# A change to a kernel

A Trainium2 kernel in raw Bass. Each change is traced through the code before it is run; then its result is given, and at the end why.

## The inputs

From the reference program:

~~~python
kernel_name = 'mk_lm_tower_d1_tok_ids768_r4_bd8a55'
~~~

The reference program's inputs, by name, type and shape:

~~~text
x: int32 [16, 128]
itok_BS_0_15: int32 [16, 128]
itok_BS_0_3: int32 [16, 128]
itok_BS_0_9999: int32 [16, 128]
itok_BS_0_2047: int32 [16, 128]
fside_BS_age_tau: float32 [16, 128]
fside_BS_delays_tau: float32 [16, 128]
L0_tok_word_table: float32 [8000, 192]
L0_tok_modalities_table: float32 [16, 192]
L0_tok_seg_table: float32 [4, 192]
L0_tok_npi_table: float32 [2500, 192]
L0_tok_posi_table: float32 [512, 192]
L0_tok_age_w: float32 [1, 191]
L0_tok_age_b: float32 [191]
L0_tok_age_w0: float32 [1, 1]
L0_tok_age_b0: float32 [1]
L0_tok_delay_w: float32 [1, 191]
L0_tok_delay_b: float32 [191]
L0_tok_delay_w0: float32 [1, 1]
L0_tok_delay_b0: float32 [1]
L0_tok_ln_gamma: float32 [192]
L0_tok_ln_beta: float32 [192]
L0_attn_qkv_w: float32 [576, 192]
L0_attn_qkv_b: float32 [576]
L0_attn_proj_w: float32 [192, 192]
L0_attn_proj_b: float32 [192]
L0_attn_q_norm_w: float32 [16]
L0_attn_k_norm_w: float32 [16]
L0_ffn_ln_w: float32 [192]
L0_ffn_w_router: float32 [192, 16]
L0_ffn_wi: float32 [16, 192, 768]
L0_ffn_wo: float32 [16, 768, 192]
~~~

## The kernel

This version passes the check below. Parts that the changes do not touch are left out, as marked.

~~~python
from contextlib import ExitStack
import concourse.bass as bass
from concourse import mybir
F32 = mybir.dt.float32
BF16 = mybir.dt.bfloat16
I32 = mybir.dt.int32
U32 = mybir.dt.uint32
ALU = mybir.AluOpType
ACT = mybir.ActivationFunctionType
AX = mybir.AxisListType.X
P = 128
NSEQ = 16
D = 192
HALF = D // 2
HEADS = 12
HD = D // HEADS
GROUPS = 3
CHUNKS = HEADS // GROUPS
HPAD = 32
NE = 16
# ... lines 21 to 24 left out
BT = P // 2
# ... lines 26 to 29 left out
WI_COLS = FF + WI2
WO_COLS = FC * D
WCOL = WI_COLS + WO_COLS
REST = (slice(D2, P), slice(0, D2))
REST_D = (slice(P, D), slice(0, D2))
GW = GROUPS * HPAD
MODAL_V, SEG_V, WORD_V, NPI_V, POS_V = 16, 4, 8000, 2500, 512
T2V = D - 1
NPAIR = NSEQ // 2
NBLK = NSEQ * P // BT + NE
NTILE = NBLK // 2
ROW = 2 * D + 1
BIG = float(1 << 20)
# ... lines 43 to 56 stand in the diff
    with ctx:
        def sb(name, shape, dt=F32):
            return ctx.enter_context(nc.sbuf_tensor(name, shape, dt))
        sems = {}
        def sem(name):
            if name not in sems:
                sems[name] = ctx.enter_context(nc.semaphore("s_" + name))
            return sems[name]
        weights = sb("weights", [P, NE * WCOL])
        w_by_expert = weights[:, :].rearrange("p (e c) -> p e c", e=NE)
        shared = sb("shared", [P, SHARED])
        def carver(ap, start, end):
            at = [start]
            def carve(cols):
                a = at[0]
                at[0] += cols
# ... lines 73 to 83 stand in the diff
        qk_pad = [arena(2 * HEADS * HPAD) for _ in range(2)]
        kT = [arena(CHUNKS * P) for _ in range(2)]
        qT = [arena(CHUNKS * P) for _ in range(2)]
        arena(WCOL_SPARE)
        v_aug = [arena(HEADS * HPAD) for _ in range(2)]
        h_all = arena(NSEQ * D)
# ... lines 90 to 96 stand in the diff
        share_a(4 * WCOL - 4992 - HEADS * HPAD)
        row = [share_a(ROW) for _ in range(2)]
        h1 = [share_a(D) for _ in range(2)]
        x2 = [share_a(D) for _ in range(2)]
        o_sb = [share_a(D) for _ in range(2)]
        hid = share_b(FF)
        hidT = share_b(FC * P)
        res = [share_b(D) for _ in range(2)]
        gT = share_b(2 * P)
        grow = [share_b(ROW) for _ in range(4)]
        ident = sb("ident", [P, P])
        identb = sb("identb", [P, 3, P], BF16)
# ... lines 109 to 118 stand in the diff
        wrapped = shared[:, 2 * D + 5 * NSEQ:2 * D + 10 * NSEQ].rearrange("p (k n) -> p k n", k=5)
        qk_norm = sb("qk_norm", [GW, 2])
        qk_scale = sb("qk_scale", [GW, 1])
        mhalf = sb("mhalf", [P, 2])
        expert_iota = sb("expert_iota", [P, NE])
        token_iota = sb("token_iota", [P, NSEQ])
        pair_small = sb("small", [P, 2, 160])
        small = [pair_small[:, u, :] for u in range(2)]
# ... lines 127 to 142 stand in the diff
        blk_col = sb("blk_col", [P, NTILE], I32)
        blk_entry = sb("blk_entry", [P, NTILE], I32)
        blk_token = sb("blk_token", [P, NTILE], I32)
        half_pos = sb("half_pos", [P, 1])
        low_half = sb("low_half", [P, 1])
        oidx = [sb(f"oidx{u}", [P, 1], I32) for u in range(2)]
        psum = [ctx.enter_context(nc.psum_tensor(f"psum{u}", [P, 4, 512], F32)) for u in range(2)]
        psum_s = [psum[u][:, 0:3, :] for u in range(2)]
        psum_m = [psum[u][:, 3, :] for u in range(2)]
        def cols(tile, start, n):
            return tile[:, start:start + n]
        def both(start):
            return pair_small[:, :, start]
        STATS, MV, RSTD1, MV2, RSTD2, MV3, RSTD3, SSQ, RSTDN = 0, 8, 10, 12, 14, 16, 18, 20, 22
        NMR1, NMR2, NMR3, STATS3, RSUM, TOP, NEGTOP, EXPS, ZSUM, ONEH, SCR = 24, 25, 26, 28, 72, 84, 92, 93, 109, 110, 126
        TOPF, PRIO, BASE, KEEP, DEST, SPLITNO = 144, 145, 146, 147, 148, 149
        pair_dram = nc.dram_tensor("pair_rows", [MODAL_V * SEG_V, D], F32).ap()
        rows = nc.dram_tensor("token_rows", [NSEQ * P, ROW], F32).ap()
        lists = nc.dram_tensor("expert_lists", [BT * NLISTS, 1], I32).ap()
        def freed(eng, semaphore, value):
            if not isinstance(value, int) or value > 0:
                eng.wait_ge(semaphore, value)
        def seqs(i):
            return [(u, 2 * i + u) for u in range(2)]
# ... lines 167 to 177 stand in the diff
        N_CONST = 6
        LG = 0
        block = ctx.enter_context(nc.Block())
        @block.sync
        def _(sp):
            def load(name, dst, src):
                sp.dma_start(dst, src).then_inc(sem(name), 16)
# ... lines 185 to 191 stand in the diff
            load("const", wqkv[0:HALF, 0, :], t["qkv_wT"][0:HALF, :])
            load("const", wqkv[0:HALF + 1, 1, :], t["qkv_wT"][HALF:D + 1, :])
            load("const", wproj[0:HALF, 0, :], t["proj_wT"][0:HALF, :])
            load("const", wproj[0:HALF + 1, 1, :], t["proj_wT"][HALF:D + 1, :])
            load("const", wrout[:, :, :], t["w_router"].rearrange("(k p) f -> p k f", p=HALF))
            load("const", qk_norm[:, :], t["qk_norm"])
            sp.wait_ge(sem("zeroed"), 1)
            load("lists0", lists.rearrange("(p q) o -> p (q o)", p=P), no_token)
            def load_expert(e):
                loaded = sem(f"weights{e}")
                for b in range(2):
                    f = slice(b * WI2, (b + 1) * WI2)
                    sp.dma_start(w_by_expert[:, e, f], t["wi"][e][b * D2:b * D2 + P, f]).then_inc(loaded, 16)
# ... lines 205 to 208 left out
            def load_expert_at(e):
                at = e * WCOL
                for b in range(2):
                    f = slice(b * WI2, (b + 1) * WI2)
                    sp.dma_start(weights[:, bass.ds(at + b * WI2, WI2)],
                                 t["wi"][bass.ds(e, 1), b * D2:b * D2 + P, f].rearrange("o p f -> p (o f)")).then_inc(sem("weights"), 16)
                    sp.dma_start(weights[REST[b], bass.ds(at + FF, WI2)],
                                 t["wi"][bass.ds(e, 1), REST_D[b], f].rearrange("o p f -> p (o f)")).then_inc(sem("weights"), 16)
                sp.dma_start(weights[:, bass.ds(at + WI_COLS, WO_COLS)].rearrange("p (k f) -> p k f", k=FC),
                             t["wo"][bass.ds(e, 1), :, :].rearrange("o (k p) f -> p (o k) f", p=P)).then_inc(sem("weights"), 16)
            def store_and_load(i, experts):
                for u, n in seqs(i):
                    sp.wait_ge(sem("out0"), n + 1)
                    sp.dma_start(out[bass.ds(n * P, P), :], x2[u]).then_inc(sem("out_plain"), 16)
                    sp.dma_start(rows[bass.ds(n * P, P), :], row[u]).then_inc(sem("out_plain"), 16)
                for e in experts:
                    load_expert_at(e)
            sp.wait_ge(sem("xn"), 2)
            for e in range(EARLY):
# ... lines 228 to 234 stand in the diff
            for e in range(ARENA_FIRST + 1, NE - 2):
                load_expert(e)
            sp.wait_ge(sem("p_logit"), NSEQ)
            load_expert(NE - 2)
            load_expert(NE - 1)
            sp.wait_ge(sem("out_plain"), 32 * (NSEQ - 2))
            sp.wait_ge(sem("rows_last"), 32)
            sp.wait_ge(sem("out_last"), 32)
            sp.wait_ge(sem("scattered0"), 16 * (NTILE // 2))
# ... lines 244 to 258 stand in the diff
            nc.gpsimd.affine_select(out=ident[:, :], in_=ident[:, :], compare_op=ALU.not_equal, fill=1.0,
                                    base=0, pattern=[[-1, P]], channel_multiplier=1).then_inc(sem("ident"), 1)
            nc.gpsimd.affine_select(out=identb[:, 2, :], in_=identb[:, 2, :], compare_op=ALU.is_equal, fill=0.0,
                                    base=0, pattern=[[-1, P]], channel_multiplier=1).then_inc(sem("ident"), 1)
            nc.gpsimd.affine_select(out=identb[:, 0, :], in_=identb[:, 0, :], compare_op=ALU.is_ge, fill=0.0,
                                    base=0, pattern=[[1, P]], channel_multiplier=-1).then_inc(sem("ident"), 1)
            nc.gpsimd.memset(mhalf[:, :], -0.5).then_inc(sem("g"), 1)
            nc.gpsimd.iota(expert_iota[:, :], [[1, NE]], base=0, channel_multiplier=0,
                           allow_small_or_imprecise_dtypes=True).then_inc(sem("ident"), 1)
            nc.gpsimd.iota(token_iota[:, :], [[P, NSEQ]], base=0, channel_multiplier=1,
                           allow_small_or_imprecise_dtypes=True).then_inc(sem("ident"), 1)
            nc.gpsimd.iota(list_edge[:, :], [[BT, SPLIT]], base=BT, channel_multiplier=0,
                           allow_small_or_imprecise_dtypes=True).then_inc(sem("ident"), 1)
# ... lines 272 to 321 stand in the diff
                ).then_inc(sem("listed"), 16)
            def turn_pair(i):
                if live(i):
                    power(i, (MV3 + 1, RSTD3), "var3", "rstd3")
                    power(i, (SSQ, RSTDN), "ssq_e", "rstdn")
                    for u, n in seqs(i):
# ... lines 328 to 342 stand in the diff
                    enlist(i, 0)
                    enlist(i, 1)
                if live(i + 3):
# ... lines 346 to 352 stand in the diff
                G.indirect_dma_start(
                    out=blk_token[:, q:q + 1], out_offset=None, in_=lists,
                    in_offset=bass.IndirectOffsetOnAxis(ap=blk_entry[:, q:q + 1], axis=0),
                ).then_inc(sem(f"blk_token{q % 4}"), 16)
            def gather_rows(q):
                pool.wait_ge(sem(f"blk_token{q % 4}"), 16 * (q // 4 + 1))
                G.indirect_dma_start(
                    out=grow[q % 4], out_offset=None, in_=rows,
                    in_offset=bass.IndirectOffsetOnAxis(ap=blk_token[:, q:q + 1], axis=0),
# ... lines 362 to 370 left out
            pool.wait_ge(sem("out_plain"), 32 * (NSEQ - 2))
# ... lines 372 to 383 left out
                scatter(q)
        @block.scalar
        def _(act):
# ... lines 387 to 402 stand in the diff
                    freed(act, sem("p_xT"), 2 * i)
                    normalize(xn[u], h_all[:, bass.ds((n + 1) * D - D, D)], u, RSTD2, NMR2).then_inc(sem("xn"), 1)
            def turn_x(i, u):
                act.wait_ge(sem("p_xT"), 2 * i + u + 1)
                S.copy(xT[u][0:HALF, :], psum_s[u][0:HALF, 2, 0:2 * P]).then_inc(sem("xT"), 1)
            def squared(i, u):
                act.wait_ge(sem("p_qkv"), 2 * i + u + 1)
                freed(act, sem("ssqk0"), 2 * i)
                S.activation(squares[u], psum_s[u][:, 0, 0:2 * D], ACT.Square).then_inc(sem("sq"), 1)
            def values(i, u):
                n = 2 * i + u
                act.wait_ge(sem("p_qkv"), n + 1)
                freed(act, sem("p_pv"), n - 1 if not isinstance(i, int) or i else 0)
                S.copy(v_aug[u].rearrange("p (h d) -> p h d", d=HPAD)[:, :, 0:HD],
                       psum_s[u][:, 1, 0:D].rearrange("p (h d) -> p h d", d=HD)).then_inc(sem("v"), 1)
            def copy_pv(i, u):
                act.wait_ge(sem("p_pv"), 2 * i + u + 1)
                S.copy(pvT[u], psum_m[u][:, 0:HEADS * HPAD]).then_inc(sem("pvT"), 1)
# ... lines 421 to 432 left out
            def exp_logits(i):
                for u, n in seqs(i):
                    act.wait_ge(sem("negtop"), i + 1)
                    act.wait_ge(sem("topi"), n + 1)
                    S.activation(cols(small[u], EXPS, NE), psum_m[u][:, LG:LG + NE], ACT.Exp,
                                 bias=cols(small[u], NEGTOP, 1), accum_out=cols(small[u], ZSUM, 1)).then_inc(sem("zsum"), 1)
            def exp_scores(i, u):
                act.wait_ge(sem("p_sT"), 2 * i + u + 1)
                S.activation(probsT[u], psum_s[u].rearrange("p b c -> p (b c)"), ACT.Exp).then_inc(sem("probs"), 1)
            def turn_o(i, u):
                act.wait_ge(sem("p_oT"), 2 * i + u + 1)
                S.copy(oT[u][0:HALF, :], psum_m[u][0:HALF, 2 * P:4 * P]).then_inc(sem("oT"), 1)
            def third_norm(i):
                for u, n in seqs(i):
                    act.wait_ge(sem("nmr3"), i + 1)
                    freed(act, sem("out_plain"), 64 * i)
                    normalize(x2[u], h1[u], u, RSTD3, NMR3).then_inc(sem("x2"), 1)
            def row_square(i):
                for u, n in seqs(i):
                    act.wait_ge(sem("x2"), n + 1)
                    S.activation(o_sb[u], x2[u], ACT.Square, accum_out=cols(small[u], SSQ + 1, 1)).then_inc(sem("ssq"), 1)
# ... lines 454 to 470 stand in the diff
                    copy_pv(i, 1)
                    turn_o(i, 0)
                    turn_o(i, 1)
                if live(i + 1):
                    values(i + 1, 1)
                    if isinstance(i, int) and i == -1:
                        act.wait_ge(sem("qk_scale"), 1)
                    turn_qk(i + 1, 0)
                    turn_qk(i + 1, 1)
                if live(i + 2):
                    attn_in(i + 2)
                if live(i):
                    third_norm(i)
                    row_square(i)
                if live(i + 1):
                    turn_guard(i + 1, 0)
                    if isinstance(i, int) and i == -1:
                        act.wait_ge(sem("lists0"), 16)
                    exp_scores(i + 1, 0)
                    turn_guard(i + 1, 1)
                if live(i):
                    turn_n(i, 0)
                    turn_n(i, 1)
                if live(i + 2):
                    turn_x(i + 2, 0)
                if live(i + 1):
# ... lines 497 to 503 stand in the diff
                act.wait_ge(sem("b_gT"), q + 1)
                S.copy(gT, psum[0][:, 2, 0:2 * P]).then_inc(sem("gT"), 1)
            def relu(q):
                act.wait_ge(sem("b_hid"), q + 1)
                S.activation(hid.rearrange("p (b c) -> p b c", b=2), hid_ps, ACT.Relu).then_inc(sem("hid"), 1)
            def turn_hid(q):
                act.wait_ge(sem("b_hidT"), q + 1)
                S.copy(hidT, hidT_ps).then_inc(sem("hidT"), 1)
            for u, n in seqs(NPAIR - 1):
                act.wait_ge(sem("base"), n + 1)
                act.wait_ge(sem("normed"), n + 1)
                act.wait_ge(sem("rp"), n + 1)
# ... lines 516 to 528 left out
                    relu(q + 1)
        @block.vector
        def _(dve):
# ... lines 532 to 537 stand in the diff
                V.memset(v_aug[u].rearrange("p (h d) -> p h d", d=HPAD)[:, :, HD:HD + 1], 1.0).then_inc(sem("ones"), 1)
# ... lines 539 to 544 stand in the diff
                V.tensor_scalar(wrapped[:, k, :], rawid[:, k, :], 0.0, float(rows), ALU.is_lt, ALU.mult).then_inc(sem("wrap"), 1)
            for k, rows in tables:
                dve.wait_ge(sem("wrap"), k + 1)
                V.tensor_tensor(wrapped[:, k, :], wrapped[:, k, :], rawid[:, k, :], ALU.add).then_inc(sem("wrap"), 1)
            for k, rows in tables:
                dve.wait_ge(sem("wrap"), len(tables) + k + 1)
                V.tensor_scalar(wrapped[:, k, :], wrapped[:, k, :], 0.0, float(rows - 1), ALU.max, ALU.min).then_inc(sem("wrap"), 1)
            dve.wait_ge(sem("wrap"), 3 * len(tables))
            V.tensor_copy(ids[:, :, 0:3], wrapped[:, 0:3, :].rearrange("p k n -> p n k")).then_inc(sem("ids"), 1)
            V.scalar_tensor_tensor(ids[:, :, 3], wrapped[:, 3, :], float(SEG_V), wrapped[:, 4, :], ALU.mult, ALU.add).then_inc(sem("ids"), 1)
            dve.wait_ge(sem("pair_parts"), 32)
            V.tensor_tensor(pair_table[:, 0:D], pair_table[:, 0:D], pair_table[:, D:2 * D], ALU.add).then_inc(sem("pair_sum"), 1)
            for u in range(2):
# ... lines 558 to 603 stand in the diff
                    dve.wait_ge(sem("stats" + tag), n + 1)
                    V.bn_aggr(cols(small[u], mv_at, 2), cols(small[u], stats_at, 6)).then_inc(sem("mv" + tag), 1)
                v = both(mv_at + 1)
                dve.wait_ge(sem("mv" + tag), 2 * i + 2)
                V.tensor_scalar(v, v, eps, None, ALU.add).then_inc(sem(made), 1)
            def shift(i, mv_at, rstd_at, nmr_at, tag):
                dve.wait_ge(sem("rstd" + tag), i + 1)
                V.scalar_tensor_tensor(both(nmr_at), both(mv_at), -1.0, both(rstd_at),
# ... lines 612 to 628 stand in the diff
                    V.tensor_reduce(ms_qk[:, u, :], squares[u].rearrange("p (h d) -> p h d", d=HD), AX, ALU.add).then_inc(sem("ssqk0"), 1)
                v, y, w = (x[:, :, :].rearrange("p u h -> p (u h)") for x in (ms_qk, rs_qk, nr_qk))
                dve.wait_ge(sem("ssqk0"), 2 * i + 2)
                V.tensor_scalar(v, v, 1.0 / HD, RMS_EPS, ALU.mult, ALU.add).then_inc(sem("ssqk"), 1)
                dve.wait_ge(sem("ssqk"), i + 1)
                V.tensor_scalar(y.bitcast(I32), v.bitcast(I32), -0.5, RSQRT_BITS, ALU.mult, ALU.add).then_inc(sem("guess"), 1)
                dve.wait_ge(sem("guess"), i + 1)
                for k in range(3):
                    V.scalar_tensor_tensor(w, y, -0.5, y, ALU.mult, ALU.mult).then_inc(sem("newton"), 1)
                    dve.wait_ge(sem("newton"), 9 * i + 3 * k + 1)
                    V.tensor_tensor(w, w, v, ALU.mult).then_inc(sem("newton"), 1)
                    dve.wait_ge(sem("newton"), 9 * i + 3 * k + 2)
                    V.scalar_tensor_tensor(y, w, 1.5, y, ALU.add, ALU.mult).then_inc(sem("newton"), 1)
                    dve.wait_ge(sem("newton"), 9 * i + 3 * k + 3)
                for u, n in seqs(i):
                    V.tensor_tensor(qk_pad[u].rearrange("p (h d) -> p h d", d=HPAD)[:, :, 0:HD],
                                    psum_s[u][:, 0, 0:2 * D].rearrange("p (h d) -> p h d", d=HD),
                                    rs_qk[:, u, :].unsqueeze(2).broadcast_to([P, 2 * HEADS, HD]), ALU.mult).then_inc(sem("qk"), 1)
# ... lines 647 to 664 left out
                    freed(dve, sem("base"), 2 * i)
# ... lines 666 to 696 left out
            def place(i):
# ... lines 698 to 700 left out
                    V.reciprocal(row[u][:, 2 * D:2 * D + 1], cols(s, ZSUM, 1)).then_inc(sem("rp"), 1)
# ... lines 702 to 724 left out
                V.scalar_tensor_tensor(both(DEST), both(SPLITNO), 1.0 - BT * NLISTS, both(DEST), ALU.mult, ALU.add).then_inc(sem("dest3"), 1)
                dve.wait_ge(sem("dest3"), i + 1)
                V.scalar_tensor_tensor(both(DEST), both(TOPF), float(SPLIT), both(DEST), ALU.mult, ALU.add).then_inc(sem("dest4"), 1)
                dve.wait_ge(sem("dest4"), i + 1)
                dve.wait_ge(sem("tokcol"), 2 * i + 2)
                V.tensor_scalar(slots[:, :], both(DEST), float(NLISTS), None, ALU.subtract).then_inc(sem("dest"), 1)
            def turn_pair(i):
                if live(i):
                    residual(i)
                    variance(i, lambda u, n: h1[u], "h1", "var3", STATS3, MV3, NORM_EPS, "3")
                if live(i + 2):
                    shift(i + 2, MV2, RSTD2, NMR2, "2")
                if live(i):
                    shift(i, MV3, RSTD3, NMR3, "3")
                if live(i + 1):
                    if isinstance(i, int) and i == -1:
                        dve.wait_ge(sem("zeros"), 4)
                    guard(i + 1, 0)
                    guard(i + 1, 1)
# ... lines 744 to 761 stand in the diff
                        dve.wait_ge(sem("const"), 16 * N_CONST)
                        V.scalar_tensor_tensor(qk_scale[:, :], qk_norm[:, 0:1], HD ** -0.5, qk_norm[:, 1:2], ALU.mult, ALU.mult).then_inc(sem("qk_scale"), 1)
                        dve.wait_ge(sem("zeros"), 2)
                    head_norm(i + 2)
                if live(i + 1):
# ... lines 767 to 776 stand in the diff
                ins.then_inc(sem("plan"), 1)
                dve.wait_ge(sem("plan"), steps[0])
            dve.wait_ge(sem("total"), NSEQ + 1)
            dve.wait_ge(sem("halves"), 3)
            big, big2 = (shared[:, 4608 + 512 * k:4608 + 512 * k + NTILE * NE].rearrange("p (j e) -> p j e", e=NE) for k in range(2))
            nb, cum, ones = (cols(plan, a, NE) for a in (16, 32, 48))
# ... lines 783 to 823 left out
            dve.wait_ge(sem("weights"), 80 * ARENA_FIRST)
# ... lines 825 to 845 left out
        def _(pe):
            T = nc.tensor
# ... lines 848 to 864 left out
            def turn_qk(i, u):
                n = 2 * i + u
                pe.wait_ge(sem("qk"), n + 1)
                for c in range(CHUNKS):
                    last = T.transpose(psum_s[u][0:GW, 2, c * P:(c + 1) * P], k_pad(u)[:, c * GW:(c + 1) * GW], ident[:, :])
                last.then_inc(sem("p_kT"), 1)
                pe.wait_ge(sem("v"), n + 1)
                for c in range(CHUNKS):
                    last = T.transpose(psum_s[u][0:GW, 1, c * P:(c + 1) * P], qk_pad[u][:, c * GW:(c + 1) * GW], ident[:, :])
                last.then_inc(sem("p_qT0"), 1)
            def guard_scores(i, u):
# ... lines 876 to 878 left out
                for h in range(HEADS):
                    c, g = divmod(h, GROUPS)
                    rows_ = slice(g * HPAD, g * HPAD + HD)
                    last = T.matmul(psum_s[u][:, g, c * P:(c + 1) * P], qT[u][rows_, c * P:(c + 1) * P],
# ... lines 883 to 895 left out
            def subtract_guard(i, u):
                pe.wait_ge(sem("guardT"), 2 * i + u + 1)
                for h in range(HEADS):
                    c, g = divmod(h, GROUPS)
                    at, rows_ = g * HPAD + c, slice(g * HPAD, g * HPAD + CHUNKS)
                    last = T.matmul(psum_s[u][:, g, c * P:(c + 1) * P], identb[rows_, 2, at:at + 1].broadcast_to([CHUNKS, P]),
                                    guardT[u][rows_, :], start=False, stop=c == CHUNKS - 1)
                last.then_inc(sem("p_sT"), 1)
            def attend(i, u):
                pe.wait_ge(sem("probs"), 2 * i + u + 1)
                freed(pe, sem("total"), 2 * i + 1 if not isinstance(i, int) or i else 0)
                for h in range(HEADS):
                    c, g = divmod(h, P // HPAD)
                    at = (h % GROUPS * CHUNKS + h // GROUPS) * P
                    last = T.matmul(psum_m[u][g * HPAD:(g + 1) * HPAD, c * P:(c + 1) * P], v_aug[u][:, h * HPAD:(h + 1) * HPAD],
                                    probsT[u][:, at:at + P], start=True, stop=True)
                last.then_inc(sem("p_pv"), 1)
            def turn_pv(i, u):
                pe.wait_ge(sem("pvT"), 2 * i + u + 1)
                for c in range(HEADS * HPAD // P):
                    last = T.transpose(psum_m[u][:, c * P:(c + 1) * P], pvT[u][:, c * P:(c + 1) * P], ident[:, :])
# ... lines 917 to 939 left out
            def turn_pair(i):
                if live(i):
                    attend(i, 0)
                    attend(i, 1)
                    turn_pv(i, 0)
                    turn_pv(i, 1)
                if live(i + 1):
                    turn_qk(i + 1, 0)
                if live(i):
                    turn_o(i, 0)
                    turn_o(i, 1)
                    project(i, 0)
                    project(i, 1)
                if live(i + 1):
                    turn_qk(i + 1, 1)
                    guard_scores(i + 1, 0)
                    guard_scores(i + 1, 1)
                    turn_guard(i + 1, 0)
                    scores_T(i + 1, 0)
                    subtract_guard(i + 1, 0)
                    turn_guard(i + 1, 1)
                    scores_T(i + 1, 1)
                if live(i):
                    turn_n(i, 0)
                    turn_n(i, 1)
                if live(i + 2):
                    turn_x(i + 2, 0)
                if live(i + 1):
                    subtract_guard(i + 1, 1)
                if live(i):
                    logits(i, 0)
                    logits(i, 1)
                if live(i + 2):
                    qkv(i + 2, 0)
                    turn_x(i + 2, 1)
                if live(i):
                    places(i, 0)
# ... lines 977 to 983 stand in the diff
            hid_ps = psum[0][:, 0:2, 0:WI2]
            hidT_ps = psum[1][:, 0:2, :].rearrange("p b c -> p (b c)")[:, 0:FC * P]
            def turn_rows(q):
                pe.wait_ge(sem(f"rows{q % 4}"), 16 * (q // 4 + 1))
                g, to = grow[q % 4], psum[0][:, 2, :]
                T.transpose(to[:, 0:P], g[:, 0:P], ident[:, :])
                T.transpose(to[:, P:2 * P], g[:, D2:D], ident[:, :]).then_inc(sem("b_gT"), 1)
            def hidden(q):
# ... lines 992 to 997 left out
                for b in range(2):
                    for k in range(2):
                        at = (1 - b) * P + k * BT
                        last = T.matmul(hid_ps[k * BT:(k + 1) * BT, b, :], gT[REST[b], at:at + BT],
                                        w_now[q % 2][k][REST[b], FF:WI_COLS], start=False, stop=True)
                last.then_inc(sem("b_hid"), 1)
            def turn_hid(q):
                pe.wait_ge(sem("hid"), q + 1)
                for c in range(FC):
                    last = T.transpose(hidT_ps[:, c * P:(c + 1) * P], hid[:, c * P:(c + 1) * P], ident[:, :])
                last.then_inc(sem("b_hidT"), 1)
            def output(q):
# ... lines 1010 to 1012 left out
                for c in range(FC):
                    for k in range(2):
                        last = T.matmul(psum[q % 2][k * BT:(k + 1) * BT, 3, 0:D], hidT[:, c * P + k * BT:c * P + (k + 1) * BT],
                                        w_now[q % 2][k][:, WI_COLS + c * D:WI_COLS + (c + 1) * D], start=c == 0, stop=c == FC - 1)
                last.then_inc(sem("b_y"), 1)
# ... lines 1018 to 1026 left out
def kernel(**inputs):
    import numpy as np
    import concourse.bacc as bacc
    from concourse.bass_utils import run_bass_kernel_spmd
    a = {k: np.asarray(v) for k, v in inputs.items()}
    tok = "L0_tok_"
    ids = [a["x"], a["itok_BS_0_9999"], a["itok_BS_0_2047"], a["itok_BS_0_15"], a["itok_BS_0_3"]]
# ... lines 1034 to 1050 stand in the diff
        "w_router": a["L0_ffn_w_router"],
        "wi": a["L0_ffn_wi"],
        "wo": a["L0_ffn_wo"],
    }
    arrays = {"in_" + k: np.ascontiguousarray(v) for k, v in arrays.items()}
# ... lines 1056 to 1062 left out
~~~

## The check

Each version is built for the chip and then run in the instruction-level simulator with its race detector on. The run must end, and the outputs must be finite and agree with the reference within bounds. A version can fail by a data race, a semaphore race, a deadlock, NaN or inf, wrong values, a read of memory that it has not written, or a refusal by the build. The simulator fills memory that was never written with NaN and refuses most reads of bytes that still belong to an earlier tile.

## Change 1, to the kernel above

~~~diff
--- before.py
+++ after.py
@@ -43,14 +43,12 @@
 RSQRT_BITS = 1597463007.0
 ROUND = 12582912.0
 TWO_PI = 6.283185307179586
-TWO_PI_HI = 6.28125
-TWO_PI_LO = TWO_PI - TWO_PI_HI
-PI_BELOW = 3.1415925
+TWO_PI_BELOW = 6.283185
+WAVE = 4
 LN_EPS, NORM_EPS, RMS_EPS = 1e-12, 1e-5, 1e-6
 SHARED = 13188
 ARENA_FIRST = 9
-WCOL_SPARE = 3072
-ARENA_SPARE = 384
+WCOL_SPARE = 3968
 def tower_kernel(nc, t, out):
     assert NBLK == 48 and NTILE == 24
     ctx = ExitStack()
@@ -73,11 +71,10 @@
                 assert at[0] <= end, (at[0], end)
                 return ap[:, a:a + cols]
             return carve
-        arena = carver(weights, ARENA_FIRST * WCOL + ARENA_SPARE, NE * WCOL)
+        arena = carver(weights, ARENA_FIRST * WCOL, NE * WCOL)
         share_a = carver(shared, 0, SHARED)
         share_b = carver(shared, 0, SHARED)
-        terms = [arena(6 * D) for _ in range(2)]
-        turns = [arena(2 * D) for _ in range(2)]
+        tau_rows = arena(WCOL)[0:4, 0:NSEQ * P]
         xn = [arena(D) for _ in range(2)]
         xT = [arena(2 * P) for _ in range(2)]
         squares = [arena(2 * D) for _ in range(2)]
@@ -90,7 +87,9 @@
         oT = [arena(2 * P) for _ in range(2)]
         pvT = [share_a(HEADS * HPAD) for _ in range(2)]
         nT = oT
-        probsT = [share_a(HEADS * P) for _ in range(2)]
+        probs_pair = share_a(2 * HEADS * P)
+        probsT = [probs_pair[:, u * HEADS * P:(u + 1) * HEADS * P] for u in range(2)]
+        waves = [x.rearrange("p (n f) -> p n f", n=WAVE) for x in probsT]
         wqkv = share_a(2 * 3 * D)[0:HALF + 1, :].rearrange("p (k f) -> p k f", k=2)
         wproj = share_a(2 * D)[0:HALF + 1, :].rearrange("p (k f) -> p k f", k=2)
         w_now = [[share_b(WCOL) for _ in range(2)] for _ in range(2)]
@@ -109,10 +108,9 @@
         guard16 = [sb(f"guard16{u}", [P, GW], BF16) for u in range(2)]
         guardT = [sb(f"guardT{u}", [GW, P], BF16) for u in range(2)]
         wrout = sb("wrout", [HALF, 2, NE])
-        vectors = sb("vectors", [P, 7, D])
-        t2v_w, t2v_b = vectors[:, 0:2, :], vectors[:, 2:4, :]
-        gamma_bc, beta_bc, lnw_bc = (vectors[:, k, :] for k in (4, 5, 6))
-        tau = sb("tau", [P, 2, NSEQ])
+        vectors = sb("vectors", [P, 3, D])
+        gamma_bc, beta_bc, lnw_bc = (vectors[:, k, :] for k in range(3))
+        time_w = sb("time_w", [4, 2 * D + 1])
         ids = sb("ids", [P, NSEQ, 4], I32)
         pair_table = shared[0:MODAL_V * SEG_V, 0:2 * D]
         rawid = shared[:, 2 * D:2 * D + 5 * NSEQ].bitcast(I32).rearrange("p (k n) -> p k n", k=5)
@@ -127,16 +125,16 @@
         ms_qk = sb("ms_qk", [P, 2, 2 * HEADS])
         rs_qk = sb("rs_qk", [P, 2, 2 * HEADS])
         nr_qk = sb("nr_qk", [P, 2, 2 * HEADS])
-        idx4 = [sb(f"idx4{u}", [P, 4], I32) for u in range(2)]
         slots = sb("slot_i", [P, 2], I32)
         slot_i = [slots[:, u:u + 1] for u in range(2)]
         tops = sb("top_i", [P, 2, 8], U32)
         top_i = [tops[:, u, :] for u in range(2)]
         onehot16 = [sb(f"onehot16{u}", [P, NE], BF16) for u in range(2)]
         total = sb("total", [P, NE])
-        no_token = shared[:, 1152:1152 + P].bitcast(I32)
+        no_token = shared[:, 560:560 + P].bitcast(I32)
         tok_col = [sb(f"tok_col{u}", [P, 1], I32) for u in range(2)]
         list_edge = sb("list_edge", [P, SPLIT])
+        round_up = sb("round_up", [P, 1])
         plan = shared[:, 5888:6288]
         blk_idx = sb("blk_idx", [P, NTILE])
         blk_pen = sb("blk_pen", [P, NTILE])
@@ -167,11 +165,7 @@
         def live(i):
             return not isinstance(i, int) or 0 <= i < NPAIR
         def phase_a(eng, ahead, turn):
-            for i in range(-ahead, 1):
-                turn(i)
-            with eng.Fori(1, NPAIR - ahead) as i:
-                turn(i)
-            for i in range(NPAIR - ahead, NPAIR):
+            for i in range(-ahead, NPAIR):
                 turn(i)
         EARLY = 3
         assert ARENA_FIRST - EARLY == NPAIR - 2
@@ -185,7 +179,8 @@
             load("raw_ids", rawid[:, :, :], t["ids"].rearrange("k p n -> p k n"))
             load("pair_parts", pair_table[:, 0:D], t["modal_table"].unsqueeze(1).broadcast_to([MODAL_V, SEG_V, D]))
             load("pair_parts", pair_table[:, D:2 * D], t["seg_table"].unsqueeze(0).broadcast_to([MODAL_V, SEG_V, D]))
-            load("vectors", tau[:, :, :], t["taus"].rearrange("k p n -> p k n"))
+            load("time", tau_rows[2:4, :], t["taus"])
+            load("time", time_w[:, :], t["time_w"])
             load("vectors", vectors[:, :, :], t["vectors"].partition_broadcast(P))
             sp.wait_ge(sem("pair_sum"), 1)
             load("pair_stored", pair_dram, pair_table[:, 0:D])
@@ -228,7 +223,7 @@
                 load_expert_at(e)
             with sp.Fori(0, ARENA_FIRST - EARLY) as i:
                 store_and_load(i, [i + EARLY])
-            sp.wait_ge(sem("summed"), NSEQ)
+            sp.wait_ge(sem("p_time"), NSEQ // WAVE)
             load_expert(ARENA_FIRST)
             store_and_load(NPAIR - 2, [])
             sp.wait_ge(sem("p_sT"), NSEQ)
@@ -244,15 +239,6 @@
             sp.wait_ge(sem("scattered1"), 16 * (NTILE // 2))
         @block.gpsimd
         def _(pool):
-            turn = {name: pool.alloc_register("turn_" + name) for name in ("idx4", "rp", "dest")}
-            for name, first in (("idx4", 11), ("rp", 3), ("dest", 2)):
-                pool.reg_mov(turn[name], first)
-            def arrived(name, value):
-                if isinstance(value, int):
-                    pool.wait_ge(sem(name), value)
-                else:
-                    pool.wait_ge(sem(name), turn[name])
-                    pool.reg_add(turn[name], turn[name], 1)
             nc.gpsimd.memset(ident[:, :], 0.0).then_inc(sem("g"), 1)
             nc.gpsimd.memset(identb[:, :, :], 1.0).then_inc(sem("g"), 1)
             pool.wait_ge(sem("g"), 2)
@@ -272,50 +258,38 @@
             nc.gpsimd.iota(blk_idx[:, :], [[2, NTILE]], base=0, channel_multiplier=0,
                            allow_small_or_imprecise_dtypes=True).then_inc(sem("ident"), 1)
             G = nc.gpsimd
-            def gather_tables(i, u, part):
-                n = 2 * i + u
-                if part == 0:
-                    freed(pool, sem("summed"), 2 * i)
-                    G.tensor_copy(idx4[u][:, :], ids[:, bass.ds(n, 1), :].rearrange("p a k -> p (a k)")).then_inc(sem("idx4"), 1)
-                    arrived("idx4", n + 1)
+            def gather_tables(i, parts):
                 tables = (t["word_table"], t["npi_table"], t["posi_table"], pair_dram)
-                for k in (2 * part, 2 * part + 1):
-                    if k == 3 and isinstance(i, int) and n == 0:
-                        pool.wait_ge(sem("pair_stored"), 16)
-                    G.indirect_dma_start(
-                        out=terms[u][:, k * D:(k + 1) * D], out_offset=None, in_=tables[k],
-                        in_offset=bass.IndirectOffsetOnAxis(ap=idx4[u][:, k:k + 1], axis=0),
-                    ).then_inc(sem(f"gathered{u}"), 16)
+                for k in parts:
+                    for u, n in seqs(i):
+                        if k == 0:
+                            pool.wait_ge(sem("timed"), n // WAVE + 1)
+                        else:
+                            pool.wait_ge(sem(f"gathered{n}"), 16 * k)
+                        if k == 3 and n == 0:
+                            pool.wait_ge(sem("pair_stored"), 16)
+                        G.indirect_dma_start(
+                            out=h_all[:, n * D:(n + 1) * D], out_offset=None, in_=tables[k],
+                            in_offset=bass.IndirectOffsetOnAxis(ap=ids[:, n, k:k + 1], axis=0),
+                            compute_op=ALU.add,
+                        ).then_inc(sem(f"gathered{n}"), 16)
             def power(i, src, made, done):
                 pool.wait_ge(sem(made), i + 1)
                 G.tensor_tensor(both(src[1]), both(src[0]), mhalf[:, :], ALU.pow).then_inc(sem(done), 1)
             def embed(i):
                 power(i, (MV + 1, RSTD1), "var1", "rstd1")
-            def scale_shift(i):
-                if isinstance(i, int) and i == 0:
-                    pool.wait_ge(sem("vectors"), 32)
-                for u, n in seqs(i):
-                    h = h_all[:, bass.ds(n * D, D)]
-                    pool.wait_ge(sem("ident"), 7)
-                    pool.wait_ge(sem("ln1a"), n + 1)
-                    G.tensor_tensor(h, h, gamma_bc, ALU.mult).then_inc(sem("ln1b"), 1)
-                for u, n in seqs(i):
-                    h = h_all[:, bass.ds(n * D, D)]
-                    pool.wait_ge(sem("ident"), 7)
-                    pool.wait_ge(sem("ln1b"), n + 1)
-                    G.tensor_tensor(h, h, beta_bc, ALU.add).then_inc(sem("h"), 1)
             def unrouted(i, u):
                 n = 2 * i + u
-                pool.wait_ge(sem("base"), n + 1 if isinstance(i, int) else turn["rp"])
-                arrived("rp", n + 1)
+                pool.wait_ge(sem("base"), n + 1)
+                pool.wait_ge(sem("rp"), n + 1)
                 G.tensor_scalar(x2[u], row[u][:, 0:D], row[u][:, 2 * D:2 * D + 1], None, ALU.mult).then_inc(sem("rp_n"), 1)
                 pool.wait_ge(sem("rp_n"), n + 1)
                 G.tensor_tensor(x2[u], x2[u], row[u][:, D:2 * D], ALU.add).then_inc(sem("out0"), 1)
             def enlist(i, u):
                 if u == 0:
-                    if isinstance(i, int) and i == 0:
+                    if i == 0:
                         pool.wait_ge(sem("lists0"), 16)
-                    arrived("dest", i + 1)
+                    pool.wait_ge(sem("dest"), i + 1)
                 G.indirect_dma_start(
                     out=lists, out_offset=bass.IndirectOffsetOnAxis(ap=slot_i[u], axis=0),
                     in_=tok_col[u][:, :], in_offset=None, bounds_check=BT * NLISTS - 1, oob_is_err=False,
@@ -328,15 +302,11 @@
                         pool.wait_ge(sem("x2"), n + 1)
                         G.tensor_tensor(row[u][:, D:2 * D], x2[u], h1[u], ALU.add).then_inc(sem("base"), 1)
                 if live(i + 4):
-                    gather_tables(i + 4, 0, 0)
+                    gather_tables(i + 4, (0, 1))
                 if live(i + 3):
                     embed(i + 3)
                 if live(i + 4):
-                    gather_tables(i + 4, 1, 0)
-                    gather_tables(i + 4, 0, 1)
-                    gather_tables(i + 4, 1, 1)
-                if live(i + 3):
-                    scale_shift(i + 3)
+                    gather_tables(i + 4, (2, 3))
                 if live(i):
                     unrouted(i, 0)
                     unrouted(i, 1)
@@ -346,7 +316,8 @@
                     power(i + 3, (MV2 + 1, RSTD2), "var2", "rstd2")
             pool.wait_ge(sem("g"), 3)
             pool.wait_ge(sem("ids"), 2)
-            phase_a(pool, 4, turn_pair)
+            for i in range(-4, NPAIR):
+                turn_pair(i)
             pool.wait_ge(sem("listed"), 16 * NSEQ)
             def list_tile(q):
                 pool.wait_ge(sem("blk_entry"), 1)
@@ -387,16 +358,13 @@
             S = nc.scalar
             def normalize(dst, src, u, rstd, nmr):
                 return S.activation(dst, src, ACT.Identity, scale=cols(small[u], rstd, 1), bias=cols(small[u], nmr, 1))
-            def sines(i, u):
-                r = turns[u].rearrange("p (k d) -> p k d", k=2)
-                a = terms[u][:, 4 * D:6 * D].rearrange("p (k d) -> p k d", k=2)
-                act.wait_ge(sem("reduced"), 2 * i + u + 1)
-                S.activation(a[:, :, 0:T2V], r[:, :, 0:T2V], ACT.Sin).then_inc(sem("sin"), 1)
-            def ln1(i):
-                for u, n in seqs(i):
-                    h = h_all[:, bass.ds(n * D, D)]
-                    act.wait_ge(sem("nmr1"), i + 1)
-                    normalize(h, h, u, RSTD1, NMR1).then_inc(sem("ln1a"), 1)
+            def sines(w):
+                act.wait_ge(sem("p_time"), w + 1)
+                freed(act, sem("timed"), w - 1)
+                S.activation(waves[w % 2], psum[w % 2][:, :, 0:2 * D], ACT.Identity, bias=round_up[:, 0:1]).then_inc(sem("rounded"), 1)
+            def sines_on(w):
+                act.wait_ge(sem("fraction"), w + 1)
+                S.activation(waves[w % 2], waves[w % 2], ACT.Sin, scale=TWO_PI_BELOW).then_inc(sem("sin"), 1)
             def attn_in(i):
                 for u, n in seqs(i):
                     act.wait_ge(sem("nmr2"), i + 1)
@@ -454,17 +422,9 @@
             def turn_pair(i):
                 if live(i + 1):
                     turn_x(i + 1, 1)
-                if live(i + 3):
-                    sines(i + 3, 0)
                 if live(i + 1):
                     squared(i + 1, 0)
-                if live(i + 3):
-                    sines(i + 3, 1)
-                if live(i + 1):
                     squared(i + 1, 1)
-                if live(i + 2):
-                    ln1(i + 2)
-                if live(i + 1):
                     values(i + 1, 0)
                 if live(i):
                     copy_pv(i, 0)
@@ -497,7 +457,13 @@
                     exp_scores(i + 1, 1)
                 if live(i):
                     exp_logits(i)
-            phase_a(act, 3, turn_pair)
+            act.wait_ge(sem("round_up"), 1)
+            for w in range(NSEQ // WAVE):
+                sines(w)
+                if w:
+                    sines_on(w - 1)
+            sines_on(NSEQ // WAVE - 1)
+            phase_a(act, 2, turn_pair)
             hid_ps = psum[0][:, 0:2, 0:WI2]
             hidT_ps = psum[1][:, 0:2, :].rearrange("p b c -> p (b c)")[:, 0:FC * P]
             def turn_rows(q):
@@ -532,6 +498,8 @@
             V = nc.vector
             logit_turn = dve.alloc_register("turn_logit")
             dve.reg_mov(logit_turn, 3)
+            V.memset(round_up[:, :], ROUND).then_inc(sem("round_up"), 1)
+            V.memset(tau_rows[0:2, :], 1.0).then_inc(sem("tau_ones"), 1)
             for u in range(2):
                 for tile in (xT[u], oT[u]):
                     V.memset(tile[HALF:HALF + 1, :], 1.0).then_inc(sem("ones"), 1)
@@ -539,6 +507,8 @@
                 V.memset(v_aug[u].rearrange("p (h d) -> p h d", d=HPAD)[:, :, HD + 1:HPAD], 0.0).then_inc(sem("ones"), 1)
             V.memset(no_token, 0).then_inc(sem("zeroed"), 1)
             V.memset(total[:, :], 0.0).then_inc(sem("total"), 1)
+            dve.wait_ge(sem("time"), 32)
+            V.tensor_scalar(time_w[:, 0:2 * D], time_w[:, 0:2 * D], 1.0 / TWO_PI, None, ALU.mult).then_inc(sem("time_w"), 1)
             dve.wait_ge(sem("raw_ids"), 16)
             tables = list(enumerate((WORD_V, NPI_V, POS_V, MODAL_V, SEG_V)))
             for k, rows in tables:
@@ -558,46 +528,28 @@
                 V.memset(qk_pad[u], 0.0).then_inc(sem("zeros"), 1)
             for u in range(2):
                 V.memset(guard16[u][:, :], 0.0).then_inc(sem("zeros"), 1)
-            dve.wait_ge(sem("vectors"), 32)
+            dve.wait_ge(sem("vectors"), 16)
             dve.wait_ge(sem("ident"), 7)
             V.tensor_scalar(low_half[:, :], token_iota[:, 0:1], float(BT), None, ALU.is_ge).then_inc(sem("halves"), 1)
             dve.wait_ge(sem("halves"), 1)
             V.scalar_tensor_tensor(half_pos[:, :], low_half[:, :], -float(BT), token_iota[:, 0:1], ALU.mult, ALU.add).then_inc(sem("halves"), 1)
             V.tensor_scalar(blk_idx[:, :], blk_idx[:, :], low_half[:, 0:1], None, ALU.add).then_inc(sem("halves"), 1)
-            def reduce_args(i):
-                a = [terms[u][:, 4 * D:6 * D].rearrange("p (k d) -> p k d", k=2) for u in range(2)]
-                for u, n in seqs(i):
-                    freed(dve, sem("summed"), 2 * i)
-                    for k in range(2):
-                        V.scalar_tensor_tensor(a[u][:, k, :], t2v_w[:, k, :], tau[:, k, bass.ds(n, 1)], t2v_b[:, k, :],
-                                               ALU.mult, ALU.add).then_inc(sem("arg"), 1)
-                r = [turns[u].rearrange("p (k d) -> p k d", k=2) for u in range(2)]
-                for u, n in seqs(i):
-                    dve.wait_ge(sem("arg"), 2 * n + 2)
-                    freed(dve, sem("sin"), 2 * i)
-                    V.tensor_scalar(r[u], a[u], 1.0 / TWO_PI, ROUND, ALU.mult, ALU.add).then_inc(sem("turn0"), 1)
-                for u, n in seqs(i):
-                    dve.wait_ge(sem("turn0"), n + 1)
-                    V.tensor_scalar(r[u], r[u], ROUND, None, ALU.subtract).then_inc(sem("turn1"), 1)
-            def reduce_args_on(i):
-                a = [terms[u][:, 4 * D:6 * D].rearrange("p (k d) -> p k d", k=2) for u in range(2)]
-                r = [turns[u].rearrange("p (k d) -> p k d", k=2) for u in range(2)]
-                for u, n in seqs(i):
-                    x = a[u][:, :, 0:T2V]
-                    dve.wait_ge(sem("turn1"), n + 1)
-                    V.scalar_tensor_tensor(x, r[u][:, :, 0:T2V], -TWO_PI_HI, x, ALU.mult, ALU.add).then_inc(sem("turn2"), 1)
-                for u, n in seqs(i):
-                    x, y = a[u][:, :, 0:T2V], r[u][:, :, 0:T2V]
-                    dve.wait_ge(sem("turn2"), n + 1)
-                    V.scalar_tensor_tensor(y, y, -TWO_PI_LO, x, ALU.mult, ALU.add).then_inc(sem("turn3"), 1)
-                for u, n in seqs(i):
-                    y = r[u][:, :, 0:T2V]
-                    dve.wait_ge(sem("turn3"), n + 1)
-                    V.tensor_scalar(y, y, PI_BELOW, -PI_BELOW, ALU.min, ALU.max).then_inc(sem("reduced"), 1)
+            def fraction(w):
+                dve.wait_ge(sem("rounded"), w + 1)
+                t0 = psum[w % 2][:, :, 0:2 * D]
+                V.scalar_tensor_tensor(waves[w % 2], waves[w % 2], ROUND, t0, ALU.subtract, ALU.subtract, reverse1=True).then_inc(sem("fraction"), 1)
+            def add_times(w):
+                h = h_all[:, w * WAVE * D:(w + 1) * WAVE * D].rearrange("p (n d) -> p n d", n=WAVE)
+                dve.wait_ge(sem("fraction"), w + 1)
+                V.tensor_copy(h[:, :, T2V:D], psum[w % 2][:, :, 2 * D:2 * D + 1]).then_inc(sem("linear"), 1)
+                dve.wait_ge(sem("sin"), w + 1)
+                x = waves[w % 2]
+                V.tensor_tensor(h[:, :, 0:T2V], x[:, :, 0:T2V], x[:, :, D:D + T2V], ALU.add).then_inc(sem("timed"), 1)
             def variance(i, src, source, made, stats_at, mv_at, eps, tag):
                 for u, n in seqs(i):
                     dve.wait_ge(sem("ident"), 7)
-                    dve.wait_ge(sem(source), n + 1)
+                    if source:
+                        dve.wait_ge(sem(source), n + 1)
                     V.bn_stats(cols(small[u], stats_at, 6), src(u, n)).then_inc(sem("stats" + tag), 1)
                 for u, n in seqs(i):
                     dve.wait_ge(sem("ident"), 7)
@@ -612,17 +564,20 @@
                                        ALU.mult, ALU.mult).then_inc(sem("nmr" + tag), 1)
             def h_of(u, n):
                 return h_all[:, bass.ds(n * D, D)]
-            def sum_terms(i):
-                for u, n in seqs(i):
-                    dve.wait_ge(sem("sin"), n + 1)
-                    dve.wait_ge(sem(f"gathered{u}"), 64 * (i + 1))
-                    V.tensor_tensor(terms[u][:, 0:3 * D], terms[u][:, 0:3 * D], terms[u][:, 3 * D:6 * D], ALU.add).then_inc(sem("added0"), 1)
-                for u, n in seqs(i):
-                    dve.wait_ge(sem("added0"), n + 1)
-                    V.tensor_tensor(terms[u][:, 0:D], terms[u][:, 0:D], terms[u][:, D:2 * D], ALU.add).then_inc(sem("added1"), 1)
-                for u, n in seqs(i):
-                    dve.wait_ge(sem("added1"), n + 1)
-                    V.tensor_tensor(h_of(u, n), terms[u][:, 0:D], terms[u][:, 2 * D:3 * D], ALU.add).then_inc(sem("summed"), 1)
+            def embed_stats(i):
+                for u, n in seqs(i):
+                    dve.wait_ge(sem(f"gathered{n}"), 64)
+                variance(i, h_of, None, "var1", STATS, MV, LN_EPS, "1")
+                for u, n in seqs(i):
+                    h = h_of(u, n)
+                    dve.wait_ge(sem("mv1"), 2 * i + u + 1)
+                    V.scalar_tensor_tensor(h, h, cols(small[u], MV, 1), gamma_bc, ALU.subtract, ALU.mult).then_inc(sem("centred"), 1)
+            def embed_done(i):
+                for u, n in seqs(i):
+                    h = h_of(u, n)
+                    dve.wait_ge(sem("rstd1"), i + 1)
+                    dve.wait_ge(sem("centred"), n + 1)
+                    V.scalar_tensor_tensor(h, h, cols(small[u], RSTD1, 1), beta_bc, ALU.mult, ALU.add).then_inc(sem("h"), 1)
             def head_norm(i):
                 for u, n in seqs(i):
                     dve.wait_ge(sem("sq"), n + 1)
@@ -744,18 +699,10 @@
                 if live(i):
                     experts_eps(i)
                 if live(i + 3):
-                    variance(i + 3, h_of, "summed", "var1", STATS, MV, LN_EPS, "1")
+                    embed_stats(i + 3)
                 if live(i):
                     experts_in(i)
-                if live(i + 4):
-                    reduce_args(i + 4)
-                if live(i):
                     choose(i)
-                if live(i + 3):
-                    shift(i + 3, MV, RSTD1, NMR1, "1")
-                if live(i + 4):
-                    reduce_args_on(i + 4)
-                if live(i):
                     place(i)
                 if live(i + 2):
                     if isinstance(i, int) and i == -2:
@@ -767,10 +714,14 @@
                     attended(i + 1, 0)
                     attended(i + 1, 1)
                 if live(i + 3):
+                    embed_done(i + 3)
                     variance(i + 3, h_of, "h", "var2", STATS, MV2, NORM_EPS, "2")
-                if live(i + 4):
-                    sum_terms(i + 4)
-            phase_a(dve, 4, turn_pair)
+            for w in range(NSEQ // WAVE):
+                fraction(w)
+                if w:
+                    add_times(w - 1)
+            add_times(NSEQ // WAVE - 1)
+            phase_a(dve, 3, turn_pair)
             steps = [0]
             def planned(ins):
                 steps[0] += 1
@@ -977,7 +928,16 @@
                     places(i, 1)
                 if live(i + 2):
                     qkv(i + 2, 1)
+            pe.wait_ge(sem("time_w"), 1)
+            pe.wait_ge(sem("tau_ones"), 1)
+            for w in range(NSEQ // WAVE):
+                freed(pe, sem("linear"), w - 1)
+                for k in range(WAVE):
+                    n = w * WAVE + k
+                    last = T.matmul(psum[w % 2][:, k, 0:2 * D + 1], tau_rows[0:4, n * P:(n + 1) * P], time_w[0:4, :], start=True, stop=True)
+                last.then_inc(sem("p_time"), 1)
             pe.wait_ge(sem("ident"), 7)
+            pe.wait_ge(sem("linear"), NSEQ // WAVE)
             pe.wait_ge(sem("ones"), 8)
             pe.wait_ge(sem("const"), 16 * N_CONST)
             phase_a(pe, 2, turn_pair)
@@ -1034,17 +994,24 @@
     qk_norm = np.zeros((GROUPS, HPAD, 2), a["L0_attn_q_norm_w"].dtype)
     qk_norm[:, :HD, 0] = a["L0_attn_q_norm_w"]
     qk_norm[:, :HD, 1] = a["L0_attn_k_norm_w"]
+    time_w = np.zeros((4, 2 * D + 1), a[tok + "age_w"].dtype)
+    for k, name in enumerate(("age", "delay")):
+        time_w[k, k * D:k * D + T2V] = a[tok + name + "_b"]
+        time_w[k, 2 * D:] = a[tok + name + "_b0"]
+        time_w[2 + k, k * D:k * D + T2V] = a[tok + name + "_w"][0]
+        time_w[2 + k, 2 * D:] = a[tok + name + "_w0"][0]
     arrays = {
         "ids": np.stack([x.T for x in ids]),
-        "taus": np.stack([a["fside_BS_age_tau"].T, a["fside_BS_delays_tau"].T]),
+        "taus": np.stack([a["fside_BS_age_tau"].reshape(-1), a["fside_BS_delays_tau"].reshape(-1)]),
+        "time_w": time_w,
         "word_table": a[tok + "word_table"],
         "npi_table": a[tok + "npi_table"],
         "posi_table": a[tok + "posi_table"],
         "modal_table": a[tok + "modalities_table"],
         "seg_table": a[tok + "seg_table"],
         "vectors": np.concatenate([a[tok + x].reshape(-1) for x in (
-            "age_w", "age_w0", "delay_w", "delay_w0", "age_b", "age_b0", "delay_b", "delay_b0", "ln_gamma", "ln_beta",
-        )] + [a["L0_ffn_ln_w"]]).reshape(7, D),
+            "ln_gamma", "ln_beta",
+        )] + [a["L0_ffn_ln_w"]]).reshape(3, D),
         "qkv_wT": np.concatenate([a["L0_attn_qkv_w"].T, a["L0_attn_qkv_b"][None]]),
         "proj_wT": np.concatenate([a["L0_attn_proj_w"].T, a["L0_attn_proj_b"][None]]),
         "qk_norm": qk_norm.reshape(GW, 2),
~~~

### Trace

1. Diff in order.
- Constants: `TWO_PI_BELOW`, `WAVE = 4`, spare 3968.
- Arena: `terms` and `turns` go, `tau_rows` comes.
- Shared: `probs_pair` and `waves`; `no_token` moves to 560.
- `vectors` shrinks to 3 rows; `time_w` and `round_up` are new; `tau` and `idx4` go.
- `phase_a` is unrolled.
- SP: two "time" loads, and `p_time` replaces `summed`.
- Pool: accumulating gathers straight into `h_all`, semaphores `gathered{n}`; `scale_shift` and the turn registers go.
- ACT: `sines`, `sines_on`; `ln1` goes.
- DVE: `fraction`, `add_times`, `embed_stats`, `embed_done`.
- PE: 16 time matmuls.
- Host: `time_w`, flat taus, shorter vectors.

2. Does the arena still fit, and do expert loads land on dead bytes? The shared layout (3840 + 1152 = 4992, padded to four WCOL) is consistent with WCOL = 2304; FF's line is left out. The arena has 7 x 2304 = 16128 columns. Sum: tau_rows 2304, xn 2688, xT 3200, squares 3968, qk_pad 5504, kT 6528, qT 7552, spare 11520, v_aug 12288, h_all 15360, oT 15872. It fits. Expert 9 covers 0..2304, only `tau_rows`. Experts 10 to 13 end at 11520, exactly before v_aug, and wait `p_sT` at 16. Experts 14 and 15 wait `p_logit` at 16. Expert 9 waits `p_time` at 4, which follows the last matmul reading `tau_rows`. Closed.

3. Named SBUF tensors: vectors lose 3072 bytes, `time_w` adds 1540, and tau and idx4 leave. The total shrinks.

4. Shared region: waves occupy 768..3840. Pair_table 0..384, rawid 384..464, wrapped 464..544 and `no_token` 560..688 all lie under pvT (0..768). Can `copy_pv(0,1)` overwrite `no_token` before the list store reads it? ACT waits `lists0` at 16 in turn -1, ahead of `copy_pv` in turn 0. Pair_table is guarded through `pair_stored`, then the gathers, then everything that leads to p_pv. Closed.

5. First bytes of the PE operands. Rows 0:2 come from the memset (`tau_ones`), rows 2:4 from the DMA. `time_w` is scaled after `dve.wait_ge(sem("time"), 32)`, which is the total of both loads, so its increment also covers the tau DMA. Column 384 stays unscaled as intended. K = 4, start partition 0, and 385 fp32 is 1540 bytes, inside one bank. SP issues the time loads before its own wait on pair_sum, so DVE's early wait cannot lock.

6. Waves by hand.
- PE: w = 0 and 1 run free; w = 2 waits linear 1; w = 3 waits linear 2.
- ACT: sines 0, sines 1, on 0, sines 2 (timed 1), on 1, sines 3 (timed 2), on 2, on 3.
- DVE: fraction 0, fraction 1, add 0 (sin 1), fraction 2 (rounded 3), add 1 (sin 2), fraction 3, add 2, add 3.

Sin 1 is issued before sines 2, and sin 2 before sines 3. No cycle.

7. PSUM banks: could ACT `sines(2)` read psum[0] while DVE `add_times(0)` reads its column? `p_time` 3 requires PE w = 2, which waits linear 1, the end of that copy. Linear 1 also follows fraction 1 and rounded 1. At w = 3 the same holds with linear 2. Before phase A, PE waits linear 4, freeing both halves. Closed.

8. Waves buffer: `sines(w)` overwrites waves[w % 2] after timed w-1, which is add(w-2). In-place Sin waits for fraction. Closed for w = 2 and 3.

9. Does the gather see column 191? Pool waits `timed` only, while column 191 comes from the preceding DVE copy that increments `linear`. The Trainium skill's ScalarE/VectorE queue text calls these queues strict FIFO, with the next op not starting until the pipe empties unless it reads early. The copy touches four elements per partition, and the add after it is far longer. Earlier code needs ordered DVE completions too: `wait arg >= 2` with four increments outstanding from one queue is meaningful only if completions are counted in order. The same order covers add_times(3) reading waves[1] before `exp_scores(0, 1)`. These two places rest on completion order and a wait on a later DVE increment, rather than on a wait on the access's own; they hold under that order, with some residue of doubt.

10. Gather chain: k = 0 waits timed n//4+1 (n = 0: 1, n = 7: 2, n = 15: 4). k = 1, 2, 3 wait 16, 32, 48 on their own semaphore, so each accumulate starts after the earlier one has fully landed. The Trainium skill's DMA page ties accumulation to the GpSimd queue, which is used, and demands exactly this wait. Destinations are distinct rows. Offsets `ids[:, n, k:k+1]` are [P,1], ready at ids 2. k = 3 at n = 0 waits pair_stored.

11. Layer norm: `embed_stats(0)` waits gathered0 and gathered1 at 64. Then stats, mv1, var1, pool rstd1, while `centred` subtracts the mean and multiplies by gamma. `embed_done` waits rstd1 and centred, then increments `h`. Pool turn -4 has issued all of pair 0's gathers and turn -3 answers var1, so DVE turn -3 advances. MV and RSTD1 rewrites for the next pair come after `h` has been waited on by the var2 chain. Gamma is covered by vectors 16, now one load.

12. Ahead counts: DVE has no i+4 work left and starts at -3; ACT has no i+3 work and starts at -2. First-turn special cases at -2 and -1 are still visited. Static ints pass through `freed` and the isinstance tests. `logit_turn` simply may go unused.

13. Values: t0 is the argument in turns. Adding ROUND in fp32 rounds to integer, then `reverse1` gives t0 minus the rounded value, at most 0.5 in size. Times 6.283185 this stays within 3.1415925, the old clamp. Host flattening gives index n*128+p, matching `tau_rows[..., n*P:(n+1)*P]`. The linear column sums both biases and both weights. Zero columns give sin 0 and are skipped. Fraction has one PSUM and one SBUF input, legal for DVE. ACT reads 1536 elements over four banks, under the 4K limit.

14. Semaphores: 14 extra gathered names and about ten new ones against about a dozen removed; the total cannot be formed from what is printed.

15. Weighing: nothing certain was found. The riskiest new access is the gather's read-modify-write of column 191 after the DVE copy, closed by the `timed` increment behind `linear` on one FIFO queue. Residual risks are that order and the accumulating indirect form. The forecast is that the version runs and agrees.

Verdict before the run: it passes the check (chance of passing: 80 in 100).

### Result

The version passed the check. It also gave the right result on a Trainium2 chip.

## Why change 1 passed

A near version failed with a semaphore race:

~~~text
SemaphoreRace: DVE (I-1808) waits for semaphore $130 s_gathered0 >= 64, which can be met by Pool (I-244) (incremented it to 16), Pool (I-252) (incremented it to 32), Pool (I-260) (incremented it to 48), Pool (I-269) (incremented it to 64) and also by Pool (I-244) (incremented it to 16), Pool (I-252) (incremented it to 32), Pool (I-260) (incremented it to 48), Pool (I-269) (incremented it to 64), Pool (I-277) (incremented it to 80), Pool (I-285) (incremented it to 96): on hardware the wait may pass after either.
~~~

From that version to this one:

~~~diff
--- before.py
+++ after.py
@@ -49,6 +49,5 @@
 SHARED = 13188
 ARENA_FIRST = 9
-WCOL_SPARE = 3072
-ARENA_SPARE = 384
+WCOL_SPARE = 3968
 def tower_kernel(nc, t, out):
     assert NBLK == 48 and NTILE == 24
@@ -73,7 +72,8 @@
                 return ap[:, a:a + cols]
             return carve
-        arena = carver(weights, ARENA_FIRST * WCOL + ARENA_SPARE, NE * WCOL)
+        arena = carver(weights, ARENA_FIRST * WCOL, NE * WCOL)
         share_a = carver(shared, 0, SHARED)
         share_b = carver(shared, 0, SHARED)
+        tau_rows = arena(WCOL)[0:4, 0:NSEQ * P]
         xn = [arena(D) for _ in range(2)]
         xT = [arena(2 * P) for _ in range(2)]
@@ -111,5 +111,4 @@
         vectors = sb("vectors", [P, 3, D])
         gamma_bc, beta_bc, lnw_bc = (vectors[:, k, :] for k in range(3))
-        tau_rows = arena(NSEQ * P)[0:4, :]
         time_w = sb("time_w", [4, 2 * D + 1])
         ids = sb("ids", [P, NSEQ, 4], I32)
@@ -225,4 +224,5 @@
             with sp.Fori(0, ARENA_FIRST - EARLY) as i:
                 store_and_load(i, [i + EARLY])
+            sp.wait_ge(sem("p_time"), NSEQ // WAVE)
             load_expert(ARENA_FIRST)
             store_and_load(NPAIR - 2, [])
@@ -266,5 +266,5 @@
                             pool.wait_ge(sem("timed"), n // WAVE + 1)
                         else:
-                            pool.wait_ge(sem(f"gathered{u}"), 64 * i + 16 * k)
+                            pool.wait_ge(sem(f"gathered{n}"), 16 * k)
                         if k == 3 and n == 0:
                             pool.wait_ge(sem("pair_stored"), 16)
@@ -273,5 +273,5 @@
                             in_offset=bass.IndirectOffsetOnAxis(ap=ids[:, n, k:k + 1], axis=0),
                             compute_op=ALU.add,
-                        ).then_inc(sem(f"gathered{u}"), 16)
+                        ).then_inc(sem(f"gathered{n}"), 16)
             def power(i, src, made, done):
                 pool.wait_ge(sem(made), i + 1)
@@ -567,5 +567,5 @@
             def embed_stats(i):
                 for u, n in seqs(i):
-                    dve.wait_ge(sem(f"gathered{u}"), 64 * (i + 1))
+                    dve.wait_ge(sem(f"gathered{n}"), 64)
                 variance(i, h_of, None, "var1", STATS, MV, LN_EPS, "1")
                 for u, n in seqs(i):
~~~

The accumulating gathers could most easily have broken. In the near version each parity kept one semaphore for all its pairs: `.then_inc(sem(f"gathered{u}"), 16)`. DVE waited `64 * (i + 1)`.

Pool's turn issues `gather_tables(i + 4, (0, 1))` before `embed(i + 3)`, the first wait on DVE's statistics. So for pair 1, sequence 2 can add its k = 0 and k = 1 increments before DVE has passed its wait for sequence 0. Its k = 0 gather waits only on `timed`, so it can be in flight beside sequence 0's k = 3 gather; its k = 1 gather waits for 80. That matches the message: `s_gathered0 >= 64` can be met with Pool's 16, 32, 48 and 64, or with 80 and 96 added.

The Trainium skill's DMA page gives the rule: two DMAs in flight on one semaphore can fill each other's count, so a wait may pass before the earlier one has landed. Statistics could then read a row still missing part of table 3.

Here `gathered{n}` receives four increments in total. `pool.wait_ge(sem(f"gathered{n}"), 16 * k)` orders them, and `dve.wait_ge(sem(f"gathered{n}"), 64)` asks for all of them. No other sequence can contribute.

The trace in hindsight. Step 10 decided it: it has the waits "16, 32, 48 on their own semaphore". It covers order within one sequence but never says that the private semaphore keeps the next pair's early gathers out of DVE's wait for 64. Step 15 ranks column 191 as riskiest instead.

Step 9 is false in "unless it reads early": the VectorE page says a next op that is not held starts earlier, and that the DRAIN is no data-visibility fence. The pass on both simulator and chip settles that these runs agreed; it does not prove that order.

The carve sums in step 2 and the wave schedule in step 6 recount correctly. WCOL = 2304 and `logit_turn` going unused rest on left-out lines. The semaphore total, left open in step 14, was accepted by the build.

To carry over. When DMA chains for successive items run ahead of their consumer, check whether a later item's increment on the same semaphore can be issued before the earlier item's final wait has passed; a semaphore per item, with each increment in its chain waited for, closes it.
